# A change to a kernel

A Trainium2 kernel in raw Bass. Each change is traced through the code before it is run; then its result is given, and at the end why.

## The kernel

This version passes the check below. Parts that the changes do not touch are left out, as marked.

~~~python
from contextlib import ExitStack
import numpy as np
import concourse.bass as bass
from concourse import mybir
F32 = mybir.dt.float32
F32R = mybir.dt.float32r
ALU = mybir.AluOpType
ACT = mybir.ActivationFunctionType
AX_X = mybir.AxisListType.X
P = 128
B = 32
NPATCH = 36
NIMG = NPATCH + 1
NTXT = 128
S = NIMG + NTXT
D = 192
DA = D + 1
PD = 768
HID = 768
NH = 12
HD = D // NH
NE = 4
NF = NE + 1
PAIRS = B // 2
KP = PD // P
KH = HID // P
KD = (128, 64)
KA = (128, 65)
EPS = 1e-5
TB = 120
TG = 4
GT = TB * TG
GROUPS = B * S // GT
assert GROUPS * GT == B * S
PXW = NTXT + 64 + S
TILE_OF = (0, 2, 1)
HEAD_SCALE = float(HD) ** -0.5
class Steps:
    def __init__(self, sem, eng):
        self.sem, self.eng, self.base, self.k = sem, eng, 0, 0
    def at(self, base):
        self.base, self.k = base, 0
    def link(self, ins):
        self.k += 1
        ins.then_inc(self.sem, 1)
        self.eng.wait_ge(self.sem, self.base + self.k)
    def link_aggregate(self, ins, pad):
        self.link(ins)
        self.eng.memset(pad, 0.0)
def build_program(nc, a, out):
    ctx = ExitStack()
    def sem(name):
        return ctx.enter_context(nc.semaphore(name))
    def sb(stack, name, shape, dt=F32):
        return stack.enter_context(nc.sbuf_tensor(name, shape, dt))
    h1d = nc.dram_tensor("h1_scratch", [B, S, D], F32, kind="Internal").ap()
    x1d = nc.dram_tensor("x1_scratch", [B, S, D], F32, kind="Internal").ap()
    PS = ctx.enter_context(nc.psum_tensor("PS", [P, 8, 512], F32))
    ident = sb(ctx, "ident", [P, P])
    eps_half = sb(ctx, "minus_half", [P, 8])
    pad = sb(ctx, "pad", [P, 1])
    b1c = sb(ctx, "b1c", [P, NF, KH])
    g2c = sb(ctx, "g2c", [P, 2])
    b2c = sb(ctx, "b2c", [P, 2])
    gwf = sb(ctx, "gwf", [P, 2, NE])
    gbb = sb(ctx, "gbb", [P, NE])
    one = ExitStack()
    wlin = sb(one, "wlin", [P, KP, D])
    lnp_g = sb(one, "lnp_g", [P, KP])
    lnp_b = sb(one, "lnp_b", [P, KP])
    lin_bias = sb(one, "lin_bias", [P, D])
    g2m = sb(one, "g2m", [P, D])
    b2m = sb(one, "b2m", [P, D])
    clsb = sb(one, "clsb", [P, D])
    AT = sb(one, "AT", [P, 2, DA])
    wva = sb(one, "wva", [P, 2, D])
    fg = sb(one, "fg", [P, 2])
    fb = sb(one, "fb", [P, 2])
    wqk = sb(one, "wqk", [P, 2, 6, NH // 3, 32])
    XP = sb(one, "XP", [P, PD])
    XN = sb(one, "XN", [P, PD])
    XNT = sb(one, "XNT", [P, KP, P])
    Y = sb(one, "Y", [P, D])
    Y2 = sb(one, "Y2", [P, D])
    H = sb(one, "H", [P, 3, D])
    XA = sb(one, "XA", [P, 3, DA])
    XAT = sb(one, "XAT", [P, 2, 2, D])
    GS = sb(one, "GS", [P, 2, 2, DA])
    T1 = sb(one, "T1", [P, 2, 2, D])
    PM = sb(one, "PM", [P, 2, 2, D])
    U = sb(one, "U", [P, 3, D])
    Z = sb(one, "Z", [P, 3, D])
    ZT = sb(one, "ZT", [P, 2, 2, D])
    wv = sb(one, "wv", [P, 2, D])
    qkb = sb(one, "qkb", [P, 6])
    vb = sb(one, "vb", [P, D])
    ow = sb(one, "ow", [P, 2, D])
    ob = sb(one, "ob", [P, D])
    UB = sb(one, "UB", [P, 3, D])
    parity = sb(one, "parity", [P, 2])
    qb = sb(one, "qb", [P, 3, 2])
    Q = sb(one, "Q", [P, 3, 2, 2, D])
    K = sb(one, "K", [P, 3, 2, D])
    VX = sb(one, "VX", [P, 2, 2, NH, 32])
    PX = sb(one, "PX", [P, 2, 3, PXW])
    CT = sb(one, "CT", [P, 3, 3 * P])
    rec = sb(one, "rec", [P, 3, NH])
    CN = sb(one, "CN", [P, 3, D])
    CNT = sb(one, "CNT", [P, 2, 3 * P])
    st = sb(one, "st", [P, 5, 3, 6])
    mv = sb(one, "mv", [P, 5, 3, 2])
    ve = sb(one, "ve", [P, 5, 3])
    rs = sb(one, "rs", [P, 5, 3])
    mx = sb(one, "mx", [P, 6, 6])
    nb = sb(one, "nb", [P, 6, 6])
    setup = ExitStack()
    lnp_rep = sb(setup, "lnp_rep", [P, KP, P])
    fb_rep = sb(setup, "fb_rep", [P, 2, P])
    vbT = sb(setup, "vbT", [P, 2, P])
    wqa = sb(setup, "wqa", [P, 2, DA])
    wka = sb(setup, "wka", [P, 2, DA])
    setup.close()
    PT = sb(one, "PT", [P, 6, 3, 2 * D])
    H1 = sb(one, "H1", [P, 3, D])
    X1 = sb(one, "X1", [P, 3, D])
    rb2 = sb(one, "rb2", [1, NF, D])
    rw1 = sb(one, "rw1", [P, NF, 2, HID])
    rw2 = sb(one, "rw2", [P, NF, KH, D])
    one.close()
    two = ctx
    w1r = sb(two, "w1r", [P, NF, 4, HID], F32R)
    w2r = sb(two, "w2r", [P, NF, KH, 2 * D], F32R)
    b2r = sb(two, "b2r", [33, NF, D], F32R)
    ones33 = sb(two, "ones33", [33, TB], F32R)
    onesf = sb(two, "onesf", [33, TB])
    gwr = sb(two, "gwr", [P, 4, NE], F32R)
    tri = sb(two, "tri", [P, NE, NE])
    X = sb(two, "X", [TB, TG, D])
    HH = sb(two, "HH", [TB, TG, D])
    ACC = sb(two, "ACC", [TB, TG, D])
    X2 = sb(two, "X2", [TB, TG, D])
    Z2 = sb(two, "Z2", [TB, TG, D])
    XH = sb(two, "XH", [P, 2, GT], F32R)
    XL = sb(two, "XL", [P, 2, GT], F32R)
    XS = sb(two, "XS", [P, 2, GT], F32R)
    ZF = sb(two, "ZF", [P, 2, GT])
    GF = sb(two, "GF", [P, 3, GT])
    GH = sb(two, "GH", [P, 2, KH, GT], F32R)
    GL = sb(two, "GL", [P, 2, KH, GT], F32R)
# ... lines 150 to 163 left out
    euler = sb(two, "euler", [TB, TG, NE])
    const_in = sem("const_in")
    ident_ready = sem("ident_ready")
    zeroed = sem("zeroed")
    setup_ps = sem("setup_ps")
    setup_dve = sem("setup_dve")
# ... lines 170 to 173 left out
    dve_step = sem("dve_step")
# ... lines 175 to 219 left out
    w2hi_ready = sem("w2hi_ready")
    w2lo_ready = sem("w2lo_ready")
    x_in = sem("x_in")
    hh_in = sem("hh_in")
    actT_ps = sem("actT_ps")
    actT_hi = sem("actT_hi")
# ... lines 226 to 231 left out
    high_ready = sem("high_ready")
    hid_ready = sem("hid_ready")
    down_ps = sem("down_ps")
    down_read = sem("down_read")
    var2_ready = sem("var2_ready")
    rstd2_ready = sem("rstd2_ready")
    z2_ready = sem("z2_ready")
    acc_init = sem("acc_init")
    out_ready = sem("out_ready")
    out_stored = sem("out_stored")
    def probT_views(g):
        u, c = g // 3, g % 3
        t, half = TILE_OF[u // 2], u % 2
        src = PS[:, 4 + g % 2, 0:3 * P]
        dst = PT[:, 3 * half + c, :, :]
        if t < 2:
            return dst[:, :, D * t:D * t + P], src.rearrange("p (h q) -> p h q", h=3)
        return dst.rearrange("p h (b q) -> p h b q", b=2)[:, :, :, P:D], src.rearrange("p (h b q) -> p h b q", h=3, b=2)
    UPS = NF * KH
    DOWNS = NF * TG
    HALF = (range(KH // 2), range(KH // 2, KH))
    def order(more):
        return (1, 0, 2, 3, 4) if more else (1, 2, 3, 4)
    def high_by_act(slot, m):
        return m % 2 == 1
    def place(slot, more):
        return order(more).index(slot) % 2
    block = ctx.enter_context(nc.Block())
    NCONST = 49
    NVEC = 14
    def bc(ap, n):
        return ap.rearrange("(o d) -> o d", o=1).to_broadcast([n, ap.shape[-1]])
    @block.sync
    def _(sp):
        count = [0]
        def const(dst, src):
            sp.dma_start(dst, src).then_inc(const_in, 16)
            count[0] += 1
        sp.wait_ge(zeroed, 6)
        def load_pair(i):
            for b in range(2):
                sp.dma_start(XP[64 * b + 1:64 * b + NIMG, :],
                             a["patches"][bass.ds(2 * i + b, 1)].rearrange("o n d -> (o n) d")).then_inc(patches_in, 16)
            sp.dma_start(H[:, 0:2, :], a["txt"][bass.ds(2 * i, 2)].rearrange("b p d -> p b d")).then_inc(txt_in, 16)
        load_pair(0)
        const(wlin[:, :, :], a["W_lin"].rearrange("(k p) d -> p k d", p=P))
        const(lnp_g[:, :], a["lnp_g"])
        const(lnp_b[:, :], a["lnp_b"])
        const(lin_bias[:, :], bc(a["b_lin"], P))
        for b in range(2):
            const(g2m[64 * b + 1:64 * b + NIMG, :], bc(a["ln2_g"], NPATCH))
            const(b2m[64 * b:64 * b + NIMG, :], a["pos"][0, 0:NIMG, :])
            const(clsb[64 * b + 1:64 * b + NIMG, :], bc(a["ln2_b"], NPATCH))
            const(clsb[64 * b:64 * b + 1, :], a["cls"][0, :, :])
        for w, wname, bname in ((wqa, "Wq", "bq"), (wka, "Wk", "bk")):
            for k in range(2):
                const(w[0:KD[k], k, 0:D], a[wname][P * k:P * k + KD[k], :])
                const(w[0:KD[k], k, D:DA], a[bname][P * k:P * k + KD[k]].rearrange("(p o) -> p o", o=1))
        for k in range(2):
            const(wva[0:KD[k], k, :], a["WvT"][P * k:P * k + KD[k], :])
            const(fg[0:KD[k], k:k + 1], a["f1_g"][P * k:P * k + KD[k]].rearrange("(p o) -> p o", o=1))
            const(fb[0:KD[k], k:k + 1], a["f1_b"][P * k:P * k + KD[k]].rearrange("(p o) -> p o", o=1))
            const(wv[0:KD[k], k, :], a["in_wT"][P * k:P * k + KD[k], 2 * D:3 * D])
            const(ow[0:KD[k], k, :], a["out_wT"][P * k:P * k + KD[k], :])
            for c in range(3):
                for w in range(2):
                    const(wqk[0:KD[k], k, 2 * c + w, :, 0:HD],
                          a["in_wT"][P * k:P * k + KD[k], w * D + 64 * c:w * D + 64 * c + 64]
                          .rearrange("p (j e) -> p j e", e=HD))
        const(wva[64:65, 1, :], a["bv"].rearrange("(o d) -> o d", o=1))
        for j in range(4):
            const(qkb[32 * j:32 * j + HD, :], a["qk_b"][j, :, :])
        const(vb[:, :], bc(a["in_b"][2 * D:3 * D], P))
        const(ob[:, :], bc(a["out_b"], P))
        assert count[0] == NCONST, count
        def store_tile(i, src, dst, done):
            sp.dma_start(dst[bass.ds(2 * i, 2), NIMG:S, :].rearrange("b p d -> p b d"), src[:, 0:2, :]).then_inc(done, 16)
            for b in range(2):
                sp.dma_start(dst[bass.ds(2 * i + b, 1), 0:NIMG, :].rearrange("o n d -> (o n) d"),
                             src[64 * b:64 * b + NIMG, 2, :]).then_inc(done, 16)
        def pair(i, more):
            sp.wait_ge(h1_ready, i + 1)
            store_tile(i, H1, h1d, h1_stored)
            if more:
                load_pair(i + 1)
        def x1_store(i):
            sp.wait_ge(x1_ready, i + 1)
            store_tile(i, X1, x1d, x1_stored)
        pair(0, True)
        nvec = [0]
        def vec(dst, src):
            sp.dma_start(dst, src).then_inc(vec_in, 16)
            nvec[0] += 1
        def load_raw(f):
            s = raw_in[f]
            w1 = a["mlp_w1"] if f == 0 else a["exp_w1"][f - 1]
            w2 = a["mlp_w2"] if f == 0 else a["exp_w2"][f - 1]
            sp.dma_start(rw1[:, f, 0, :], w1[0:P, :]).then_inc(s, 16)
            for r in range(2):
                sp.dma_start(rw1[64 * r:64 * r + 64, f, 1, :], w1[P:D, :]).then_inc(s, 16)
            sp.dma_start(rw2[:, f, :, :], w2.rearrange("(k p) d -> p k d", p=P)).then_inc(s, 16)
        vec(b1c[:, 0, :], a["mlp_b1"])
        vec(b1c[:, 1:NF, :], a["exp_b1"])
# ... lines 335 to 341 left out
        for r in range(2):
            vec(gwf[64 * r:64 * r + 64, 1, :], a["gate_wT"][P:D, :])
        vec(gbb[:, :], bc(a["gate_b"], P))
        for f in range(NF):
            load_raw(f)
        with sp.Fori(0, PAIRS - 2) as i:
            pair(i + 1, True)
            x1_store(i)
        pair(PAIRS - 1, False)
        x1_store(PAIRS - 2)
        x1_store(PAIRS - 1)
        sp.wait_ge(h1_stored, PAIRS * 48 + 1)
        sp.wait_ge(x1_stored, PAIRS * 48 + 1)
        def rows(t, n):
            return t.rearrange("b s d -> (b s) d")[bass.ds(n * GT, GT), :].rearrange("(a p) d -> p a d", p=TB)
        def load_x(n):
            sp.dma_start(X[:, :, :], rows(x1d, n)).then_inc(x_in, 16)
        def load_hh(n):
            sp.dma_start(HH[:, :, :], rows(h1d, n)).then_inc(hh_in, 16)
        def group(n, x_load, hh_load):
            if hh_load:
                sp.wait_ge(acc_init, n + 1)
                load_hh(n + 1)
            if x_load:
                sp.wait_ge(var2_ready, n + 2)
                load_x(n + 2)
            sp.wait_ge(out_ready, n + 1)
            sp.dma_start(rows(out, n), ACC[:, :, :]).then_inc(out_stored, 16)
        load_x(0)
        load_hh(0)
        sp.wait_ge(var2_ready, 1)
        load_x(1)
        with sp.Fori(0, GROUPS - 2) as n:
            group(n, True, True)
        group(GROUPS - 2, False, True)
        group(GROUPS - 1, False, False)
        sp.wait_ge(out_stored, GROUPS * 16 + 1)
        assert nvec[0] == NVEC, nvec
    @block.gpsimd
    def _(pool):
        nc.gpsimd.memset(XP[:, :], 0.0).then_inc(zeroed, 1)
        nc.gpsimd.memset(g2m[:, :], 0.0).then_inc(zeroed, 1)
        nc.gpsimd.memset(b2m[:, :], 0.0).then_inc(zeroed, 1)
        nc.gpsimd.memset(clsb[:, :], 0.0).then_inc(zeroed, 1)
        nc.gpsimd.memset(wqk[:, :, :, :, :], 0.0).then_inc(zeroed, 1)
        nc.gpsimd.memset(qkb[:, :], 0.0).then_inc(zeroed, 1)
        nc.gpsimd.memset(ident[:, :], 0.0).then_inc(ident_ready, 1)
        pool.wait_ge(ident_ready, 1)
        nc.gpsimd.affine_select(out=ident[:, :], in_=ident[:, :], compare_op=ALU.not_equal, fill=1.0, base=0,
                                pattern=[[-1, P]], channel_multiplier=1).then_inc(ident_ready, 1)
        nc.gpsimd.memset(eps_half[:, :], -0.5).then_inc(pool_step, 1)
        nc.gpsimd.memset(XA[:, :, D:DA], 1.0).then_inc(pool_step, 1)
        nc.gpsimd.memset(VX[:, :, :, :, HD:HD + 1], 1.0).then_inc(pool_step, 1)
        nc.gpsimd.memset(VX[:, :, :, :, HD + 1:32], 0.0)
        nc.gpsimd.memset(PX[:, :, :, S:NTXT + 64], 0.0).then_inc(pool_step, 1)
        pool.wait_ge(pool_step, 4)
        pool.wait_ge(attn_const_ready, 1)
        def rstd(base, k, n):
            pool.wait_ge(var_ready, base + k)
            nc.gpsimd.tensor_tensor(rs[:, k - 1, 0:n], ve[:, k - 1, 0:n], eps_half[:, 0:n], ALU.pow).then_inc(rstd_ready, 1)
        def pre(j, x1_before):
            for k, n in ((1, 1), (2, 1), (3, 3), (4, 3), (5, 3)):
                rstd(j * 5, k, n)
            pool.wait_ge(u_ready, j + 1)
            if x1_before is not None:
                pool.wait_ge(x1_ready, x1_before)
            for t in range(3):
                last = nc.gpsimd.tensor_tensor(UB[:, t, :], U[:, t, :], ob[:, :], ALU.add)
            last.then_inc(ub_ready, 1)
        pre(0, None)
        with pool.Fori(0, PAIRS - 1) as i:
            pre(i + 1, i + 1)
        pool.wait_ge(x1_ready, PAIRS)
        nc.gpsimd.memset(onesf[:, :], 1.0).then_inc(phase_done, 1)
        nc.gpsimd.memset(euler[:, :, :], float(np.e))
        nc.gpsimd.memset(tri[:, :, :], 1.0).then_inc(pool_step, 1)
        pool.wait_ge(pool_step, 5)
        nc.gpsimd.affine_select(out=tri[:, :, :], in_=tri[:, :, :], compare_op=ALU.is_gt, fill=0.0, base=0,
                                pattern=[[1, NE], [-1, NE]], channel_multiplier=0).then_inc(pool_step, 1)
        pool.wait_ge(pool_step, 6)
        def rstd2(n):
            pool.wait_ge(var2_ready, n + 1)
            nc.gpsimd.tensor_tensor(rs2[:, :], ve2[:, :], eps_half[0:TB, 0:TG], ALU.pow).then_inc(rstd2_ready, 1)
        def gates_and_acc(n):
            pool.wait_ge(ldiff_ready, n + 1)
            nc.gpsimd.tensor_tensor(lex[:, :, :], euler[:, :, :], ldf[:, :, :], ALU.pow).then_inc(lexp_ready, 1)
            pool.wait_ge(hh_in, n * 16 + 16)
            pool.wait_ge(out_stored, n * 16 + 1)
            nc.gpsimd.tensor_tensor(ACC[:, :, :], X2[:, :, :], HH[:, :, :], ALU.add).then_inc(acc_init, 1)
        rstd2(0)
        with pool.Fori(0, GROUPS - 1) as n:
            gates_and_acc(n)
            rstd2(n + 1)
        gates_and_acc(GROUPS - 1)
    @block.scalar
    def _(act):
        def copy(dst, src, scale=1.0):
            return nc.scalar.activation(dst, src, ACT.Copy, scale=scale)
        act.wait_ge(setup_ps, 1)
        copy(AT[:, 0, :], PS[:, 0, 0:DA], float(D) ** -0.5)
        copy(AT[0:65, 1, :], PS[0:65, 0, DA:2 * DA], float(D) ** -0.5).then_inc(setup_act, 1)
        act.wait_ge(setup_ps, 4)
        copy(vbT[:, 0, :], PS[:, 5, 0:P])
        copy(vbT[0:64, 1, :], PS[0:64, 5, P:2 * P]).then_inc(setup_act, 1)
        def transposed(dst, bank, rows, ready):
            copy(dst[:, 0, :, :], PS[:, bank, 0:2 * D].rearrange("p (b c) -> p b c", b=2))
            copy(dst[0:rows, 1, :, :], PS[0:rows, bank + 1, 0:2 * D].rearrange("p (b c) -> p b c", b=2)).then_inc(ready, 1)
        def exps(i, u):
            act.wait_ge(max_ready, i * 6 + u + 1)
            if u >= 2:
                act.wait_ge(probT_ps, i * 18 + 3 * (u - 2) + 3)
            for c in range(3):
                for r in range(2):
                    to = r * (NTXT + 64)
                    last = nc.scalar.activation(PX[:, u % 2, c, to:to + S], PS[:, 2 * (u % 2) + r, c * S:(c + 1) * S], ACT.Exp,
                                                bias=nb[:, u, 3 * r + c:3 * r + c + 1], scale=HEAD_SCALE)
            last.then_inc(prob_ready, 1)
        def probsT(i, *gs):
            for g in gs:
                act.wait_ge(probT_ps, i * 18 + g + 1)
                copy(*probT_views(g)).then_inc(probT_act_ready, 1)
        def xnT(j):
            act.wait_ge(xnT_ps, j + 1)
            copy(XNT[:, 0:4, :], PS[:, 6, :].rearrange("p (k c) -> p k c", k=4))
            copy(XNT[:, 4:6, :], PS[:, 7, 0:2 * P].rearrange("p (k c) -> p k c", k=2)).then_inc(xnT_ready, 1)
        def xaT(j):
            act.wait_ge(xaT_ps, j + 1)
            transposed(XAT, 6, 65, xaT_ready)
        def lin_mat(j, step):
            dst, w = ((GS, DA), (T1, D), (PM, D))[step]
            for b in range(2):
                act.wait_ge(lin_mat_ps, j * 6 + 2 * step + b + 1)
                copy(dst[:, b, 0, 0:w], PS[:, 6 + b, 0:w])
                copy(dst[0:65, b, 1, 0:w], PS[0:65, 6 + b, w:2 * w]).then_inc(lin_mat_ready, 1)
        def zT(j):
            act.wait_ge(zT_ps, j + 1)
            transposed(ZT, 6, 64, zT_ready)
        def qk(j, ms):
            for m in ms:
                act.wait_ge(qk_ps, j * 6 + m + 1)
                src = PS[:, 6 + m % 2, 0:2 * D].rearrange("p (b c) -> p b c", b=2)
                if m % 2 == 0:
                    for r in range(2):
                        last = nc.scalar.activation(Q[:, m // 2, r, :, :], src, ACT.Identity, bias=qb[:, m // 2, r:r + 1],
                                                    scale=parity[:, r:r + 1])
                else:
                    last = nc.scalar.activation(K[:, m // 2, :, :], src, ACT.Identity, bias=qkb[:, m:m + 1], scale=1.0)
                last.then_inc(qk_ready, 1)
        def contextsT(i, b):
            act.wait_ge(ctxT_ps, i * 2 + b + 1)
            src = PS[:, 2 * b, 0:2 * D].rearrange("p (c q) -> p c q", c=2)
            copy(CT[:, 0:2, P * b:P * b + P], src[:, :, 0:P])
            copy(CT[:, 0:2, 2 * P + 64 * b:2 * P + 64 * b + 64], src[:, :, P:D]).then_inc(ctxT_ready, 1)
        def normedT(i):
            act.wait_ge(cnT_ps, i + 1)
            copy(CNT[:, 0, :], PS[:, 0, 0:3 * P])
            copy(CNT[0:64, 1, :], PS[0:64, 1, 0:3 * P]).then_inc(cnT_ready, 1)
        def w1_high(f):
            if f == 0:
                act.wait_ge(v_ready, PAIRS)
                act.wait_ge(ub_ready, PAIRS)
            act.wait_ge(raw_in[f], 64)
            for k in range(2):
                last = copy(w1r[:, f, 2 * k, :], rw1[:, f, k, :])
            last.then_inc(w1hi_ready, 1)
        def w2_high(f):
            copy(w2r[:, f, :, 0:D], rw2[:, f, :, :]).then_inc(w2hi_ready, 1)
# ... lines 509 to 538 left out
        body(None, 0)
        with act.Fori(0, PAIRS - 1) as i:
            body(i, i + 1)
        body(PAIRS - 1, None)
        act.wait_ge(x1_ready, PAIRS)
        nc.scalar.activation(ones33[:, :], ident[0:33, 0:TB], ACT.Copy, scale=0.0, bias=1.0).then_inc(phase_done, 1)
        act.wait_ge(phase_done, 3)
        w2_high(0)
        w1_high(NF - 1)
        for f in range(1, NF):
            w2_high(f)
        def split_high(n, which):
            act.wait_ge(actT_ps, n * 2 + which + 1)
            if which == 0:
                copy(XH[:, which, :], PS[:, 0, 0:GT])
                copy(XS[0:64, which, :], PS[0:64, 1, 0:GT]).then_inc(actT_hi, 1)
                return
            for k, high in ((0, XH[:, which, :]), (1, XS[0:64, which, :])):
                for to in (ZF[0:KD[k], k, :], high):
                    last = nc.scalar.activation(to, PS[0:KD[k], k, 0:GT], ACT.Identity,
                                                bias=b2c[0:KD[k], k:k + 1], scale=g2c[0:KD[k], k:k + 1])
            last.then_inc(actT_hi, 1)
        def gelus(base, slot, at, ms=range(KH)):
            for m in ms:
                act.wait_ge(up_ps, base + m + 1)
                act.wait_ge(hid_ready, base + m + 1)
                nc.scalar.activation(GF[:, m % 3, :], PS[:, 2 + m % 2, 0:GT], ACT.Gelu,
                                     bias=b1c[:, slot, m:m + 1], scale=1.0).then_inc(gelu_ready, 1)
                if high_by_act(slot, m):
                    act.wait_ge(gelu_ready, base + m + 1 + 2)
                    copy(GH[:, at, m, :], GF[:, m % 3, :]).then_inc(high_ready, 1)
        def group(n, more):
            gelus(n * UPS + KH, 1, 0, HALF[0])
            if more:
                split_high(n + 1, 0)
            gelus(n * UPS + KH, 1, 0, HALF[1])
            for turn, slot in list(enumerate(order(more)))[1:]:
                gelus(n * UPS + KH + turn * KH, slot, turn % 2)
            if more:
                split_high(n + 1, 1)
        split_high(0, 0)
        gelus(0, 0, 0)
        split_high(0, 1)
        with act.Fori(0, GROUPS - 1) as n:
            group(n, True)
        group(GROUPS - 1, False)
    @block.vector
    def _(dve):
        steps = Steps(dve_step, dve)
        tt, ts, cp = nc.vector.tensor_tensor, nc.vector.tensor_scalar, nc.vector.tensor_copy
        stt = nc.vector.scalar_tensor_tensor
        for j in range(4):
            for r in range(2):
                last = nc.vector.memset(parity[32 * j:32 * j + 32, r:r + 1], float(j % 2 == r))
        steps.link(last)
        dve.wait_ge(const_in, NCONST * 16)
        cp(lnp_rep[:, :, :], lnp_b[:, :].unsqueeze(2).to_broadcast([P, KP, P]))
        cp(fb_rep[:, 0, :], fb[:, 0:1].to_broadcast([P, P]))
        cp(fb_rep[0:64, 1, :], fb[0:64, 1:2].to_broadcast([64, P])).then_inc(setup_dve, 1)
        tt(b2m[:, :], b2m[:, :], clsb[:, :], ALU.add)
        dve.wait_ge(setup_ps, 3)
        tt(lin_bias[:, :], lin_bias[:, :], PS[:, 2, 0:D], ALU.add)
        tt(qkb[:, :], qkb[:, :], PS[:, 3, 0:6], ALU.add)
        tt(vb[:, :], vb[:, :], PS[:, 4, 0:D], ALU.add).then_inc(setup_dve, 1)
        for k in range(KP):
            ts(wlin[:, k, :], wlin[:, k, :], lnp_g[:, k:k + 1], None, ALU.mult)
        for k in range(2):
            r = KD[k]
            ts(wqk[0:r, k, :, :, :], wqk[0:r, k, :, :, :], fg[0:r, k:k + 1], None, ALU.mult)
            ts(wv[0:r, k, :], wv[0:r, k, :], fg[0:r, k:k + 1], None, ALU.mult)
        dve.wait_ge(setup_ps, 5)
        steps.link(tt(ob[:, :], ob[:, :], PS[:, 6, 0:D], ALU.add))
        dve.wait_ge(pool_step, 4)
        tt(qb[:, :, :], qkb[:, :].rearrange("p (c w) -> p c w", w=2)[:, :, 0:1].to_broadcast([P, 3, 2]),
           parity[:, :].unsqueeze(1).to_broadcast([P, 3, 2]), ALU.mult)
        nc.vector.memset(mx[:, 0, 0:1], 0.0).then_inc(h1_stored, 1)
# ... lines 615 to 617 left out
        def stats(j, k, src, n, wide=False):
            for t in range(2 if wide else n):
                last = nc.vector.bn_stats(st[:, k - 1, t, :], src(t))
            steps.link_aggregate(last, pad[:, 0:1])
            for t in range(n):
                last = nc.vector.bn_aggr(mv[:, k - 1, t, :], st[:, k - 1, 0:2, :] if wide else st[:, k - 1, t, :])
            steps.link(last)
            ts(ve[:, k - 1, 0:n], mv[:, k - 1, 0:n, 1], EPS, None, ALU.add).then_inc(var_ready, 1)
        def normed(j, k, src, dst, n):
            dve.wait_ge(rstd_ready, j * 5 + k)
            for t in range(n):
                last = ts(dst(t), src(t), mv[:, k - 1, t, 0:1], rs[:, k - 1, t:t + 1], ALU.subtract, ALU.mult)
            return last
        def patch_stats(j):
            dve.wait_ge(patches_in, j * 32 + 32)
            stats(j, 1, lambda c: XP[:, c * PD // 2:(c + 1) * PD // 2], 1, True)
        def patch_normed(j):
            normed(j, 1, lambda t: XP[:, :], lambda t: XN[:, :], 1).then_inc(xn_ready, 1)
        def token_stats(j):
            dve.wait_ge(tok_ps, j + 1)
            steps.link(tt(Y[:, :], PS[:, 6, 0:D], lin_bias[:, :], ALU.add))
            stats(j, 2, lambda t: Y[:, :], 1)
        def tokens(j):
            dve.wait_ge(rstd_ready, j * 5 + 2)
            steps.link(stt(Y2[:, :], Y[:, :], mv[:, 1, 0, 0:1], g2m[:, :], ALU.subtract, ALU.mult))
            steps.link(stt(H[:, 2, :], Y2[:, :], rs[:, 1, 0:1], b2m[:, :], ALU.mult, ALU.add))
            dve.wait_ge(txt_in, j * 16 + 16)
            stats(j, 3, lambda t: H[:, t, :], 3)
        def lin_in(j):
            normed(j, 3, lambda t: H[:, t, :], lambda t: XA[:, t, 0:D], 3).then_inc(xa_ready, 1)
        def lin_out(j):
            dve.wait_ge(lin_ps, j + 1)
            dve.wait_ge(h1_stored, j * 48 + 1)
            tt(H1[:, 0:2, :], PS[:, 6, 0:2 * D].rearrange("p (t d) -> p t d", t=2), H[:, 0:2, :], ALU.add)
            tt(H1[:, 2, :], PS[:, 7, 0:D], H[:, 2, :], ALU.add).then_inc(h1_ready, 1)
            dve.wait_ge(h1_ready, j + 1)
            stats(j, 4, lambda t: H1[:, t, :], 3)
        def u_stats(j, ub_before):
            if ub_before is not None:
                dve.wait_ge(ub_ready, ub_before)
            normed(j, 4, lambda t: H1[:, t, :], lambda t: U[:, t, :], 3).then_inc(u_ready, 1)
            dve.wait_ge(u_ready, j + 1)
            stats(j, 5, lambda t: U[:, t, :], 3)
        def z_out(j):
            normed(j, 5, lambda t: U[:, t, :], lambda t: Z[:, t, :], 3).then_inc(z_ready, 1)
        def values(j):
            dve.wait_ge(v_ps, j + 1)
            cp(VX[:, 0, :, :, 0:HD], PS[:, 6, 0:2 * D].rearrange("p (b h e) -> p b h e", b=2, h=NH))
            for r in range(2):
                dst = VX[64 * r:64 * r + NIMG, 1, :, :, 0:HD].rearrange("p b (g r) e -> p (b g) r e", r=2)[:, :, r, :]
                src = PS[0:NIMG, 7, 0:2 * D].rearrange("p (g r e) -> p g r e", r=2, e=HD)[:, :, r, :]
                last = cp(dst, src)
            last.then_inc(v_ready, 1)
        def maxima(i, u):
            dve.wait_ge(score_ps, i * 6 + u + 1)
            src = PS[:, 2 * (u % 2):2 * (u % 2) + 2, 0:3 * S].rearrange("p a (s k) -> p a s k", s=3)
            steps.link(nc.vector.tensor_reduce(mx[:, u, :].rearrange("p (a s) -> p a s", a=2), src, AX_X, ALU.max))
            ts(nb[:, u, :], mx[:, u, :], -HEAD_SCALE, None, ALU.mult).then_inc(max_ready, 1)
        def probsT(i, *gs):
            for g in gs:
                dve.wait_ge(probT_ps, i * 18 + g + 1)
                cp(*probT_views(g)).then_inc(probT_dve_ready, 1)
        def contextsT(i):
            dve.wait_ge(ctxT_ps, i * 2 + 2)
            src = PS[:, 1, 0:2 * D].rearrange("p (b q) -> p b q", b=2)
            cp(CT[:, 2, 0:2 * P].rearrange("p (b q) -> p b q", b=2), src[:, :, 0:P])
            cp(CT[:, 2, 2 * P:3 * P].rearrange("p (b q) -> p b q", b=2), src[:, :, P:D]).then_inc(ctxT2_ready, 1)
        def contexts(i):
            for t in range(3):
                dve.wait_ge(ctx_ps, i * 3 + t + 1)
                src = PS[:, 3 + t, 0:NH * 32].rearrange("p (h e) -> p h e", h=NH)
                steps.link(nc.vector.reciprocal(rec[:, t, :], src[:, :, HD]))
                tt(CN[:, t, :].rearrange("p (h e) -> p h e", h=NH), src[:, :, 0:HD],
                   rec[:, t, :].unsqueeze(2).to_broadcast([P, NH, HD]), ALU.mult).then_inc(ctx_ready, 1)
        def x1_out(i):
            dve.wait_ge(proj_ps, i + 1)
            dve.wait_ge(ub_ready, i + 1)
            dve.wait_ge(x1_stored, i * 48 + 1)
            tt(X1[:, 0:2, :], PS[:, 2, 0:2 * D].rearrange("p (t d) -> p t d", t=2), UB[:, 0:2, :], ALU.add)
            tt(X1[:, 2, :], PS[:, 3, 0:D], UB[:, 2, :], ALU.add).then_inc(x1_ready, 1)
        def w1_low(f):
            dve.wait_ge(w1hi_ready, f + 1)
            for k in range(2):
                last = tt(w1r[:, f, 2 * k + 1, :], rw1[:, f, k, :], w1r[:, f, 2 * k, :].bitcast(F32), ALU.subtract)
            last.then_inc(w1lo_ready, 1)
        def w2_low(f):
            dve.wait_ge(w2hi_ready, f + 1)
            tt(w2r[:, f, :, D:2 * D], rw2[:, f, :, :], w2r[:, f, :, 0:D].bitcast(F32), ALU.subtract).then_inc(w2lo_ready, 1)
        def body(i, j):
            core, pre = i is not None, j is not None
# ... lines 708 to 739 left out
        before = steps.base + steps.k
        N_STEPS = 22
# ... lines 742 to 764 left out
        cp(den[:, 3:4], ident[0:TB, 0:1]).then_inc(out_stored, 1)
        def split_low(n, which):
            dve.wait_ge(actT_hi, n * 2 + which + 1)
            full = (ZF[:, 0, :], ZF[0:64, 1, :]) if which else (PS[:, 0, 0:GT], PS[0:64, 1, 0:GT])
            tt(XL[:, which, :], full[0], XH[:, which, :].bitcast(F32), ALU.subtract)
            tt(XS[64:P, which, :], full[1], XS[0:64, which, :].bitcast(F32), ALU.subtract).then_inc(actT_ready, 1)
        highs = [0]
        highs_base = lambda: highs_before[0]
        highs_before = [0]
        def hidden(base, slot, at, ms=range(KH)):
            for m in ms:
                if high_by_act(slot, m):
                    highs[0] += 1
                    dve.wait_ge(high_ready, highs_base() + highs[0])
                else:
                    dve.wait_ge(gelu_ready, base + m + 1 + 2)
                    steps.link(cp(GH[:, at, m, :], GF[:, m % 3, :]))
                tt(GL[:, at, m, :], GF[:, m % 3, :], GH[:, at, m, :].bitcast(F32),
                   ALU.subtract).then_inc(hid_ready, 1)
        def accumulate(base, slot):
            for t in range(TG):
                dve.wait_ge(down_ps, base + t + 1)
                w = comb[:, t, slot - 1:slot]
                steps.link(stt(ACC[:, t, :], PS[0:TB, 4 + t, 0:D], w, ACC[:, t, :], ALU.mult, ALU.add))
                last = stt(ACC[:, t, :], PS[0:TB, 4 + t, D:2 * D], w, ACC[:, t, :], ALU.mult, ALU.add)
                last.then_inc(down_read, 1)
                if slot == NF - 1 and t == TG - 1:
                    dve.wait_ge(down_read, base + TG + 4)
                    cp(den[:, 0:1], den[:, 1:2]).then_inc(out_ready, 1)
# ... lines 794 to 806 left out
        def x2_normed(n):
            dve.wait_ge(rstd2_ready, n + 1)
            for t in range(TG):
                last = ts(Z2[:, t, :], X2[:, t, :], mv2[:, t, 0:1], rs2[:, t:t + 1], ALU.subtract, ALU.mult)
            last.then_inc(z2_ready, 1)
# ... lines 812 to 823 left out
        def gate_weights(n):
            steps.link(tt(eqm[:, :, :, :], eqm[:, :, :, :],
                          tri[0:TB, :, :].unsqueeze(1).to_broadcast([TB, TG, NE, NE]), ALU.mult))
            steps.link(tt(gtm[:, :, :, :], gtm[:, :, :, :], eqm[:, :, :, :], ALU.add))
            steps.link(nc.vector.tensor_reduce(rank[:, :, :], gtm[:, :, :, :], AX_X, ALU.add))
            dve.wait_ge(lexp_ready, n + 1)
            steps.link(stt(gex[:, :, :], rank[:, :, :], 2.0, lex[:, :, :], ALU.is_lt, ALU.mult))
            steps.link(nc.vector.tensor_reduce(den[:, :], gex[:, :, :], AX_X, ALU.add))
            steps.link(nc.vector.reciprocal(den[:, :], den[:, :]))
            steps.link(tt(comb[:, :, :], gex[:, :, :], den[:, :].unsqueeze(2).to_broadcast([TB, TG, NE]), ALU.mult))
# ... lines 834 to 878 left out
    def _(pe):
        def mm(o, l, r, start=True, stop=True):
            return nc.tensor.matmul(o, l, r, start=start, stop=stop)
        def tr(o, x, rows=P):
            return nc.tensor.transpose(o, x, ident[0:rows, 0:rows])
        pe.wait_ge(const_in, NCONST * 16)
        pe.wait_ge(ident_ready, 2)
        for m in range(2):
# ... lines 887 to 900 left out
        tr(PS[:, 5, 0:P], vb[:, 0:P])
        tr(PS[0:64, 5, P:2 * P], vb[:, P:D]).then_inc(setup_ps, 1)
        pe.wait_ge(setup_act, 2)
        for k in range(2):
            last = mm(PS[:, 6, 0:D], vbT[0:KD[k], k, :], ow[0:KD[k], k, :], k == 0, k == 1)
        last.then_inc(setup_ps, 1)
        pe.wait_ge(attn_const_ready, 1)
        def transpose_set(x, bank, rows, ps):
            for k in range(2):
                w = rows[k]
                o = PS[0:w, bank + k, 0:2 * D].rearrange("p (b c) -> p b c", b=2)
                for b in range(2):
                    tr(o[:, b, 0:P], x[:, b, P * k:P * k + w])
                last = tr(o[:, :, P:D], x[:, 2, P * k:P * k + w])
            last.then_inc(ps, 1)
# ... lines 916 to 947 left out
        def patches_T(j, core):
            pe.wait_ge(xn_ready, j + 1)
            if core:
                pe.wait_ge(v_ready, j)
            for k in range(KP):
                last = tr(PS[:, 6 + k // 4, P * (k % 4):P * (k % 4) + P], XN[:, P * k:P * k + P])
            last.then_inc(xnT_ps, 1)
        def patch_tokens(j):
            pe.wait_ge(xnT_ready, j + 1)
            for k in range(KP):
                last = mm(PS[:, 6, 0:D], XNT[:, k, :], wlin[:, k, :], k == 0, k == KP - 1)
            last.then_inc(tok_ps, 1)
        def tokens_T(j):
            pe.wait_ge(xa_ready, j + 1)
            transpose_set(XA, 6, KA, xaT_ps)
        def lin_gram(j):
            pe.wait_ge(xaT_ready, j + 1)
            for b in range(2):
                for m in range(2):
                    o = PS[0:KA[m], 6 + b, m * DA:(m + 1) * DA]
                    mm(o, XA[:, b, P * m:P * m + KA[m]], XA[:, b, :], True, False)
                    last = mm(o, XA[64 * b:64 * b + NIMG, 2, P * m:P * m + KA[m]], XA[64 * b:64 * b + NIMG, 2, :], False, True)
                last.then_inc(lin_mat_ps, 1)
        def lin_product(j, step):
            for b in range(2):
                pe.wait_ge(lin_mat_ready, j * 6 + 2 * step + b + 1)
                for m in range(2):
                    for k in range(2):
                        l = (GS[0:KA[k], b, k, P * m:P * m + KA[m]], AT[0:KA[k], k, P * m:P * m + KA[m]])[step]
                        r = (wva[0:KA[k], k, :], T1[0:KA[k], b, k, :])[step]
                        last = mm(PS[0:KA[m], 6 + b, m * D:(m + 1) * D], l, r, k == 0, k == 1)
                last.then_inc(lin_mat_ps, 1)
        def lin_tokens(j):
            for b in range(2):
                pe.wait_ge(lin_mat_ready, j * 6 + 5 + b)
                for k in range(2):
                    mm(PS[:, 6, b * D:(b + 1) * D], XAT[0:KA[k], k, b, 0:P], PM[0:KA[k], b, k, :], k == 0, k == 1)
            for b in range(2):
                for k in range(2):
                    last = mm(PS[64 * b:64 * b + 64, 7, 0:D], XAT[0:KA[k], k, b, P:D], PM[0:KA[k], b, k, :], k == 0, k == 1)
            last.then_inc(lin_ps, 1)
        def z_T(j):
            pe.wait_ge(z_ready, j + 1)
            transpose_set(Z, 6, KD, zT_ps)
        def queries_keys(j, ms):
            for m in ms:
                if m == 0:
                    pe.wait_ge(zT_ready, j + 1)
                if m >= 2:
                    pe.wait_ge(qk_ready, j * 6 + m - 1)
                for k in range(2):
                    last = mm(PS[:, 6 + m % 2, 0:2 * D], wqk[0:KD[k], k, m, :, :], ZT[0:KD[k], k, :, :], k == 0, k == 1)
                last.then_inc(qk_ps, 1)
        def values(j):
            pe.wait_ge(qk_ready, j * 6 + 6)
            for b in range(2):
                for k in range(2):
                    mm(PS[:, 6, b * D:(b + 1) * D], ZT[0:KD[k], k, b, 0:P], wv[0:KD[k], k, :], k == 0, k == 1)
                for k in range(2):
                    last = mm(PS[0:NIMG, 7, b * D:(b + 1) * D], ZT[0:KD[k], k, b, P:P + NIMG], wv[0:KD[k], k, :], k == 0, k == 1)
            last.then_inc(v_ps, 1)
        def contexts_T(i, b):
# ... lines 1010 to 1013 left out
            for c in range(3):
                bank, col = (2 * b, c * D) if c < 2 else (1, b * D)
                for k in range(2):
                    for j in range(4):
                        half, r = j // 2, j % 2
                        rows = slice(0, P) if k == 0 else slice(64 * r, 64 * r + NIMG)
                        last = mm(PS[32 * j:32 * j + 32, bank, col:col + D], VX[rows, k, b, 4 * c + j, :],
                                  PT[rows, 3 * half + c, r if k == 0 else 2, D * b:D * b + D], k == 0, k == 1)
            last.then_inc(ctxT_ps, 1)
        def contexts(i):
            pe.wait_ge(ctxT_ready, i * 2 + 2)
            pe.wait_ge(ctxT2_ready, i + 1)
            for t in range(3):
                for c in range(3):
                    last = tr(PS[:, 3 + t, P * c:P * c + P], CT[:, c, P * t:P * t + P])
                last.then_inc(ctx_ps, 1)
        def normed_T(i):
            for t in range(3):
                pe.wait_ge(ctx_ready, i * 3 + t + 1)
                for k in range(2):
                    last = tr(PS[0:KD[k], k, P * t:P * t + P], CN[:, t, P * k:P * k + KD[k]])
            last.then_inc(cnT_ps, 1)
        def project(i):
            pe.wait_ge(cnT_ready, i + 1)
            for t in range(3):
                o = PS[:, 2, t * D:(t + 1) * D] if t < 2 else PS[:, 3, 0:D]
                for k in range(2):
                    last = mm(o, CNT[0:KD[k], k, P * t:P * t + P], ow[0:KD[k], k, :], k == 0, k == 1)
            last.then_inc(proj_ps, 1)
        def body(i, j):
# ... lines 1044 to 1080 left out
        def transpose_group(x, ps):
            for t in range(TG):
                for k in range(2):
                    last = tr(PS[0:KD[k], k, TB * t:TB * t + TB], x[:, t, P * k:P * k + KD[k]], TB)
            last.then_inc(ps, 1)
        def up(base, slot, ms=range(KH)):
            which = int(slot > 0)
            xh, xl, xs = XH[:, which, :], XL[:, which, :], XS[:, which, :]
            for m in ms:
                o = PS[:, 2 + m % 2, 0:GT]
# ... lines 1091 to 1096 left out
                mm(o, w[0:64, 3, :], xs[0:64, :], False, True).then_inc(up_ps, 1)
        def down(base, up_base, slot, at):
            for t in range(TG):
                bank = PS[0:TB, 4 + t, :]
                if t == 0:
                    pe.wait_ge(hid_ready, up_base + KH + 3)
                pe.wait_ge(down_read, base + t + 1)
                for k in range(KH):
                    mm(bank[:, 0:2 * D], GH[:, at, k, TB * t:TB * t + TB], w2r[:, slot, k, :], k == 0, False)
                    mm(bank[:, 0:D], GL[:, at, k, TB * t:TB * t + TB], w2r[:, slot, k, 0:D], False, False)
                mm(bank[:, 0:D], ones33[:, :], b2r[:, slot, :], False, True).then_inc(down_ps, 1)
        def gate(n):
            pe.wait_ge(actT_ready, n * 2 + 2)
            for t in range(TG):
                o = PS[0:TB, 0, GT + NE * t:GT + NE * t + NE]
                cols = slice(TB * t, TB * t + TB)
                mm(o, XH[:, 1, cols], gwr[:, 0, :], True, False)
                mm(o, XL[:, 1, cols], gwr[:, 0, :], False, False)
                mm(o, XH[:, 1, cols], gwr[:, 1, :], False, False)
                mm(o, XS[:, 1, cols], gwr[:, 2, :], False, False)
                last = mm(o, XS[0:64, 1, cols], gwr[0:64, 3, :], False, True)
            last.then_inc(gate_ps, 1)
# ... lines 1119 to 1139 left out
        pe.wait_ge(x_in, 16)
        transpose_group(X, actT_ps)
        pe.wait_ge(w1lo_ready, NF)
        pe.wait_ge(w2lo_ready, NF)
        pe.wait_ge(out_stored, 1)
        pe.wait_ge(actT_ready, 1)
        up(0, 0)
        down(0, 0, 0, 0)
        pe.wait_ge(z2_ready, 1)
        transpose_group(Z2, actT_ps)
        with pe.Fori(0, GROUPS - 1) as n:
            group(n, True)
        group(GROUPS - 1, False)
    ctx.close()
_RENAMED = {
    "txt": "txt", "lnp_g": "L0_tok_ln1_g", "lnp_b": "L0_tok_ln1_b", "W_lin": "L0_tok_W_lin", "b_lin": "L0_tok_b_lin",
    "ln2_g": "L0_tok_ln2_g", "ln2_b": "L0_tok_ln2_b", "pos": "L0_tok_pos_embedding", "cls": "L0_tok_cls_token",
    "Wq": "L0_attn_Wq", "bq": "L0_attn_bq", "Wk": "L0_attn_Wk", "bk": "L0_attn_bk", "bv": "L0_attn_bv",
    "f1_g": "L0_ffn_ln1_g", "f1_b": "L0_ffn_ln1_b", "in_b": "L0_ffn_in_b", "out_b": "L0_ffn_out_b",
    "mlp_w1": "L0_ffn_mlp_w1", "mlp_b1": "L0_ffn_mlp_b1", "mlp_w2": "L0_ffn_mlp_w2", "mlp_b2": "L0_ffn_mlp_b2",
    "f2_g": "L0_ffn_ln2_g", "f2_b": "L0_ffn_ln2_b", "gate_b": "L0_ffn_gate_b",
    "exp_w1": "L0_ffn_exp_w1", "exp_b1": "L0_ffn_exp_b1", "exp_w2": "L0_ffn_exp_w2", "exp_b2": "L0_ffn_exp_b2",
}
_TRANSPOSED = {"WvT": "L0_attn_Wv", "in_wT": "L0_ffn_in_w", "out_wT": "L0_ffn_out_w", "gate_wT": "L0_ffn_gate_w"}
def kernel(**inputs):
    import numpy as _np
    import concourse.bacc as _bacc
    from concourse import mybir as _mybir
    from concourse.bass_utils import run_bass_kernel_spmd as _run
    nc = _bacc.Bacc("TRN2", target_bir_lowering=False, num_devices=1)
    laid = {name: _np.ascontiguousarray(inputs[source]) for name, source in _RENAMED.items()}
    laid |= {name: _np.ascontiguousarray(_np.asarray(inputs[source]).T) for name, source in _TRANSPOSED.items()}
    for name in ("lnp_g", "lnp_b", "mlp_b1"):
        laid[name] = _np.ascontiguousarray(laid[name].reshape(-1, 128).T)
    laid["exp_b1"] = _np.ascontiguousarray(laid["exp_b1"].reshape(4, -1, 128).transpose(2, 0, 1))
    laid["qk_b"] = _np.ascontiguousarray(laid["in_b"][0:384].reshape(2, 3, 4, 16).transpose(2, 3, 1, 0)).reshape(4, 16, 6)
    x = _np.asarray(inputs["x"]).reshape(32, 3, 6, 16, 6, 16)
    laid["patches"] = _np.ascontiguousarray(x.transpose(0, 2, 4, 3, 5, 1)).reshape(32, 36, 768)
    arrays, args = {}, {}
    for name, v in laid.items():
        arrays[f"in_{name}"] = v
        args[name] = nc.dram_tensor(f"in_{name}", v.shape, _mybir.dt.from_np(v.dtype), kind="ExternalInput").ap()
    out = nc.dram_tensor("out", (32, 165, 192), _mybir.dt.from_np(_np.dtype("float32")), kind="ExternalOutput").ap()
    build_program(nc, args, out)
    r = _run(nc, [arrays], core_ids=[0])
    return r.results[0]["out"]
~~~

## The check

Each version is built for the chip and then run in the instruction-level simulator with its race detector on. The run must end, and the outputs must be finite and agree with the reference within bounds. A version can fail by a data race, a semaphore race, a deadlock, NaN or inf, wrong values, a read of memory that it has not written, or a refusal by the build. The simulator fills memory that was never written with NaN and refuses most reads of bytes that still belong to an earlier tile.

## Change 1, to the kernel above

~~~diff
--- before.py
+++ after.py
@@ -35,6 +35,11 @@
 PXW = NTXT + 64 + S
 TILE_OF = (0, 2, 1)
 HEAD_SCALE = float(HD) ** -0.5
+CONST_COLS = (("wlin", (KP, D)), ("lnp_g", (KP,)), ("lnp_b", (KP,)), ("wqa", (2, DA)), ("wka", (2, DA)),
+              ("wqk", (2, 6, NH // 3, 32)), ("wv", (2, D)), ("fg", (2,)), ("fb", (2,)),
+              ("lin_bias", (D,)), ("g2m", (D,)), ("b2m", (D,)), ("clsb", (D,)), ("qkb", (6,)), ("vb", (D,)), ("wva", (2, D)),
+              ("ob", (D,)))
+CONST_W = sum(int(np.prod(shape)) for _, shape in CONST_COLS)
 class Steps:
     def __init__(self, sem, eng):
         self.sem, self.eng, self.base, self.k = sem, eng, 0, 0
@@ -65,18 +70,18 @@
     gwf = sb(ctx, "gwf", [P, 2, NE])
     gbb = sb(ctx, "gbb", [P, NE])
     one = ExitStack()
-    wlin = sb(one, "wlin", [P, KP, D])
-    lnp_g = sb(one, "lnp_g", [P, KP])
-    lnp_b = sb(one, "lnp_b", [P, KP])
-    lin_bias = sb(one, "lin_bias", [P, D])
-    g2m = sb(one, "g2m", [P, D])
-    b2m = sb(one, "b2m", [P, D])
-    clsb = sb(one, "clsb", [P, D])
+    consts = sb(one, "consts", [P, CONST_W])
+    runs, at = {}, 0
+    for name, shape in CONST_COLS:
+        n = int(np.prod(shape))
+        runs[name] = consts[:, at:at + n]
+        at += n
+    wlin = runs["wlin"].rearrange("p (k d) -> p k d", k=KP)
+    wqk = runs["wqk"].rearrange("p (k m j e) -> p k m j e", k=2, m=6, j=NH // 3)
+    wqa, wka, wv, wva = (runs[name].rearrange("p (k d) -> p k d", k=2) for name in ("wqa", "wka", "wv", "wva"))
+    lnp_g, lnp_b, fg, fb = (runs[name] for name in ("lnp_g", "lnp_b", "fg", "fb"))
+    lin_bias, g2m, b2m, clsb, qkb, vb, ob = (runs[name] for name in ("lin_bias", "g2m", "b2m", "clsb", "qkb", "vb", "ob"))
     AT = sb(one, "AT", [P, 2, DA])
-    wva = sb(one, "wva", [P, 2, D])
-    fg = sb(one, "fg", [P, 2])
-    fb = sb(one, "fb", [P, 2])
-    wqk = sb(one, "wqk", [P, 2, 6, NH // 3, 32])
     XP = sb(one, "XP", [P, PD])
     XN = sb(one, "XN", [P, PD])
     XNT = sb(one, "XNT", [P, KP, P])
@@ -91,11 +96,6 @@
     U = sb(one, "U", [P, 3, D])
     Z = sb(one, "Z", [P, 3, D])
     ZT = sb(one, "ZT", [P, 2, 2, D])
-    wv = sb(one, "wv", [P, 2, D])
-    qkb = sb(one, "qkb", [P, 6])
-    vb = sb(one, "vb", [P, D])
-    ow = sb(one, "ow", [P, 2, D])
-    ob = sb(one, "ob", [P, D])
     UB = sb(one, "UB", [P, 3, D])
     parity = sb(one, "parity", [P, 2])
     qb = sb(one, "qb", [P, 3, 2])
@@ -104,6 +104,7 @@
     VX = sb(one, "VX", [P, 2, 2, NH, 32])
     PX = sb(one, "PX", [P, 2, 3, PXW])
     CT = sb(one, "CT", [P, 3, 3 * P])
+    ow = sb(one, "ow", [P, 2, D])
     rec = sb(one, "rec", [P, 3, NH])
     CN = sb(one, "CN", [P, 3, D])
     CNT = sb(one, "CNT", [P, 2, 3 * P])
@@ -117,8 +118,6 @@
     lnp_rep = sb(setup, "lnp_rep", [P, KP, P])
     fb_rep = sb(setup, "fb_rep", [P, 2, P])
     vbT = sb(setup, "vbT", [P, 2, P])
-    wqa = sb(setup, "wqa", [P, 2, DA])
-    wka = sb(setup, "wka", [P, 2, DA])
     setup.close()
     PT = sb(one, "PT", [P, 6, 3, 2 * D])
     H1 = sb(one, "H1", [P, 3, D])
@@ -253,57 +252,28 @@
     def order(more):
         return (1, 0, 2, 3, 4) if more else (1, 2, 3, 4)
     def high_by_act(slot, m):
-        return m % 2 == 1
+        return slot == 0
     def place(slot, more):
         return order(more).index(slot) % 2
     block = ctx.enter_context(nc.Block())
-    NCONST = 49
+    NCONST = 4
     NVEC = 14
     def bc(ap, n):
         return ap.rearrange("(o d) -> o d", o=1).to_broadcast([n, ap.shape[-1]])
     @block.sync
     def _(sp):
-        count = [0]
-        def const(dst, src):
-            sp.dma_start(dst, src).then_inc(const_in, 16)
-            count[0] += 1
-        sp.wait_ge(zeroed, 6)
+        sp.wait_ge(zeroed, 1)
         def load_pair(i):
             for b in range(2):
                 sp.dma_start(XP[64 * b + 1:64 * b + NIMG, :],
                              a["patches"][bass.ds(2 * i + b, 1)].rearrange("o n d -> (o n) d")).then_inc(patches_in, 16)
             sp.dma_start(H[:, 0:2, :], a["txt"][bass.ds(2 * i, 2)].rearrange("b p d -> p b d")).then_inc(txt_in, 16)
+        half = sum(int(np.prod(shape)) for _, shape in CONST_COLS[:7])
+        for run in (slice(0, half), slice(half, CONST_W)):
+            sp.dma_start(consts[:, run], a["attn_const"][:, run]).then_inc(const_in, 16)
+        for k in range(2):
+            sp.dma_start(ow[0:KD[k], k, :], a["out_wT"][P * k:P * k + KD[k], :]).then_inc(const_in, 16)
         load_pair(0)
-        const(wlin[:, :, :], a["W_lin"].rearrange("(k p) d -> p k d", p=P))
-        const(lnp_g[:, :], a["lnp_g"])
-        const(lnp_b[:, :], a["lnp_b"])
-        const(lin_bias[:, :], bc(a["b_lin"], P))
-        for b in range(2):
-            const(g2m[64 * b + 1:64 * b + NIMG, :], bc(a["ln2_g"], NPATCH))
-            const(b2m[64 * b:64 * b + NIMG, :], a["pos"][0, 0:NIMG, :])
-            const(clsb[64 * b + 1:64 * b + NIMG, :], bc(a["ln2_b"], NPATCH))
-            const(clsb[64 * b:64 * b + 1, :], a["cls"][0, :, :])
-        for w, wname, bname in ((wqa, "Wq", "bq"), (wka, "Wk", "bk")):
-            for k in range(2):
-                const(w[0:KD[k], k, 0:D], a[wname][P * k:P * k + KD[k], :])
-                const(w[0:KD[k], k, D:DA], a[bname][P * k:P * k + KD[k]].rearrange("(p o) -> p o", o=1))
-        for k in range(2):
-            const(wva[0:KD[k], k, :], a["WvT"][P * k:P * k + KD[k], :])
-            const(fg[0:KD[k], k:k + 1], a["f1_g"][P * k:P * k + KD[k]].rearrange("(p o) -> p o", o=1))
-            const(fb[0:KD[k], k:k + 1], a["f1_b"][P * k:P * k + KD[k]].rearrange("(p o) -> p o", o=1))
-            const(wv[0:KD[k], k, :], a["in_wT"][P * k:P * k + KD[k], 2 * D:3 * D])
-            const(ow[0:KD[k], k, :], a["out_wT"][P * k:P * k + KD[k], :])
-            for c in range(3):
-                for w in range(2):
-                    const(wqk[0:KD[k], k, 2 * c + w, :, 0:HD],
-                          a["in_wT"][P * k:P * k + KD[k], w * D + 64 * c:w * D + 64 * c + 64]
-                          .rearrange("p (j e) -> p j e", e=HD))
-        const(wva[64:65, 1, :], a["bv"].rearrange("(o d) -> o d", o=1))
-        for j in range(4):
-            const(qkb[32 * j:32 * j + HD, :], a["qk_b"][j, :, :])
-        const(vb[:, :], bc(a["in_b"][2 * D:3 * D], P))
-        const(ob[:, :], bc(a["out_b"], P))
-        assert count[0] == NCONST, count
         def store_tile(i, src, dst, done):
             sp.dma_start(dst[bass.ds(2 * i, 2), NIMG:S, :].rearrange("b p d -> p b d"), src[:, 0:2, :]).then_inc(done, 16)
             for b in range(2):
@@ -380,11 +350,6 @@
     @block.gpsimd
     def _(pool):
         nc.gpsimd.memset(XP[:, :], 0.0).then_inc(zeroed, 1)
-        nc.gpsimd.memset(g2m[:, :], 0.0).then_inc(zeroed, 1)
-        nc.gpsimd.memset(b2m[:, :], 0.0).then_inc(zeroed, 1)
-        nc.gpsimd.memset(clsb[:, :], 0.0).then_inc(zeroed, 1)
-        nc.gpsimd.memset(wqk[:, :, :, :, :], 0.0).then_inc(zeroed, 1)
-        nc.gpsimd.memset(qkb[:, :], 0.0).then_inc(zeroed, 1)
         nc.gpsimd.memset(ident[:, :], 0.0).then_inc(ident_ready, 1)
         pool.wait_ge(ident_ready, 1)
         nc.gpsimd.affine_select(out=ident[:, :], in_=ident[:, :], compare_op=ALU.not_equal, fill=1.0, base=0,
@@ -1161,6 +1126,31 @@
     "exp_w1": "L0_ffn_exp_w1", "exp_b1": "L0_ffn_exp_b1", "exp_w2": "L0_ffn_exp_w2", "exp_b2": "L0_ffn_exp_b2",
 }
 _TRANSPOSED = {"WvT": "L0_attn_Wv", "in_wT": "L0_ffn_in_w", "out_wT": "L0_ffn_out_w", "gate_wT": "L0_ffn_gate_w"}
+def attention_constants(np_, v):
+    f = np_.zeros
+    c = {name: f((128,) + shape, np_.float32) for name, shape in CONST_COLS}
+    c["wlin"][:] = v["W_lin"].reshape(KP, 128, D).transpose(1, 0, 2)
+    c["lnp_g"][:], c["lnp_b"][:] = v["lnp_g"], v["lnp_b"]
+    for name, source in (("lin_bias", v["b_lin"]), ("vb", v["in_b"][2 * D:3 * D]), ("ob", v["out_b"])):
+        c[name][:] = source
+    for b in range(2):
+        c["g2m"][64 * b + 1:64 * b + NIMG] = v["ln2_g"]
+        c["b2m"][64 * b:64 * b + NIMG] = v["pos"][0, 0:NIMG]
+        c["clsb"][64 * b + 1:64 * b + NIMG] = v["ln2_b"]
+        c["clsb"][64 * b] = v["cls"].reshape(-1)
+    for k in range(2):
+        rows, n = slice(128 * k, 128 * k + KD[k]), KD[k]
+        for name, w, bias in (("wqa", "Wq", "bq"), ("wka", "Wk", "bk")):
+            c[name][0:n, k, 0:D], c[name][0:n, k, D] = v[w][rows], v[bias][rows]
+        c["wva"][0:n, k] = v["WvT"][rows]
+        c["wv"][0:n, k] = v["in_wT"][rows, 2 * D:3 * D]
+        c["fg"][0:n, k], c["fb"][0:n, k] = v["f1_g"][rows], v["f1_b"][rows]
+        for which in range(2):
+            c["wqk"][0:n, k, which::2, :, 0:HD] = v["in_wT"][rows, which * D:(which + 1) * D].reshape(n, 3, 4, HD)
+    c["wva"][64, 1] = v["bv"]
+    for j in range(4):
+        c["qkb"][32 * j:32 * j + HD] = v["qk_b"][j]
+    return np_.ascontiguousarray(np_.concatenate([c[name].reshape(128, -1) for name, _ in CONST_COLS], axis=1))
 def kernel(**inputs):
     import numpy as _np
     import concourse.bacc as _bacc
@@ -1175,6 +1165,10 @@
     laid["qk_b"] = _np.ascontiguousarray(laid["in_b"][0:384].reshape(2, 3, 4, 16).transpose(2, 3, 1, 0)).reshape(4, 16, 6)
     x = _np.asarray(inputs["x"]).reshape(32, 3, 6, 16, 6, 16)
     laid["patches"] = _np.ascontiguousarray(x.transpose(0, 2, 4, 3, 5, 1)).reshape(32, 36, 768)
+    laid["attn_const"] = attention_constants(_np, laid)
+    for name in ("lnp_g", "lnp_b", "W_lin", "b_lin", "ln2_g", "ln2_b", "pos", "cls", "Wq", "bq", "Wk", "bk", "bv", "f1_g", "f1_b",
+                 "in_b", "out_b", "WvT", "in_wT", "qk_b"):
+        del laid[name]
     arrays, args = {}, {}
     for name, v in laid.items():
         arrays[f"in_{name}"] = v
~~~

### Trace

1. Hunks in order.
   - `CONST_COLS` and `CONST_W` are added: 17 runs of columns.
   - One SBUF tensor `consts` replaces `wlin`, `lnp_g`, `lnp_b`, `lin_bias`, `g2m`, `b2m`, `clsb`, `wva`, `fg`, `fb`, `wqk`, `wv`, `qkb`, `vb`, `ob`, `wqa` and `wka`.
   - `ow` moves to after `CT`, and `wqa`/`wka` leave the `setup` stack.
   - `high_by_act` becomes `slot == 0`.
   - `NCONST` goes from 49 to 4, SP waits `zeroed` at 1, and four const DMAs come before `load_pair(0)`.
   - Five Pool memsets are removed.
   - `attention_constants` is added on the host, and 20 inputs are deleted.

2. Widths. The first seven runs are wlin 1152, lnp_g 6, lnp_b 6, wqa 386, wka 386, wqk 1536 and wv 384, so `half` = 3856. The rest are fg 2, fb 2, four of 192, qkb 6, vb 192, wva 384 and ob 192, so `CONST_W` = 5402 (21608 bytes). The two slices cover every column once. Each view is a contiguous run, so `wqk[0:KD[k], k, m, :, :]` keeps its 128 adjacent elements and the partition stays dim 0. Every offset is a multiple of 4 bytes.

3. Does every old byte still get its value? `wqk` is zero except `[0:n, k, which::2, :, 0:16]`, filled from columns `which*D + 64c + 16j + e` by `reshape(n, 3, 4, HD)`. That is the old `2 * c + w` mapping. `g2m`, `b2m`, `clsb` and `qkb` start as host zeros, which replaces the memsets. Row `64*b` of `clsb` gets cls and of `b2m` gets pos row 0, as before. `wva[64, 1]` gets bv. `wqa[..., D]` gets the bias. `lnp_g` is already (128, 6) when packed. `qk_b[j]` is (16, 6) and fits rows `32*j:32*j+16`. The values agree.

4. Semaphores of the load. `const_in` receives 2 + 2 increments of 16, which is 64 = `NCONST * 16`. DVE and PE wait for that full value, so intermediate counts do not matter. The Trainium skill's DMA page says a full count is what shows all data landed. The memsets of `g2m` and the others are gone, so nothing else initialises `consts` and no DMA has to follow them. `zeroed` ends at 1 and the SP wait is 1. XP is the only buffer left that needs zeroing before its DMA, and its memset carries that increment.

5. Deleted inputs. The printed SP code now reads `attn_const`, `out_wT`, `patches`, `txt`, the mlp and expert weights, `mlp_b1` and `exp_b1`, and `gate_wT` and `gate_b`; all are kept. The `in_b` use for `qk_b` and the packing both come before the `del`. Lines 335 to 341 are left out; they are the second phase's vectors.

6. Space. Phase one in bytes, the sizes simply added up: `consts` 21608, then `AT` to 23152, `XNT` 32368, `H` 36208, `XAT` 41596, `GS` 44684, `T1` 47756, `PM` 50828, `ZT` 58508, `UB` 60812, `Q` 70060, `CT` 93988, `ow` 95524, and the small tiles 101932. In the same sum `PT` ends at 129580, `H1` 131884, `X1` 134188, `rb2` 138028, `rw1` 168748 and `rw2` 191788. Phase two ends near 195008 plus small tiles. Both stay well under about 208 KiB.

7. Does moving the layout put live data under `w1r`? Each f takes 12288 bytes. f = 0 to 3 covers 0 to 49152, which now holds `consts`, `AT`, XP through `T1`, and part of `PM`. `w1_high` waits `v_ready` at `PAIRS` and `ub_ready` at `PAIRS`. The first follows the last `v_ps`, so it comes after all token, linear-attention and q/k work. The second follows the last Pool read of `ob`. f = 4 covers 49152 to 61440, including `UB` and the first bytes of `Q`; it is written after `act.wait_ge(x1_ready, PAIRS)` and `phase_done` 3.

8. `ow` is read by `project` until the last `proj_ps`. Left inside `consts`, it would have lain under an early `w1r` slice. At about 94,000 to 95,600 it lies under `w2r` (61440 to 107520), which is written only after `phase_done`. The move closes this.

9. Overlays higher up. `H1` and `X1` (about 129,700 to 134,300) now lie under `XH` and `XL`. These are written after `x_in`, and SP issues `load_x(0)` only after `h1_stored` and `x1_stored` reach `PAIRS * 48 + 1`. `XS` part 0 (135488 to 137408) now lies over `rb2` (about 134,300 to 138,100); it used to lie over `rw1[:, 0]`. ACT writes it in `split_high(0, 0)`, after PE's transposes. The reader of `rb2` is in an omitted part. A DVE reader there would be ordered with this write only by an edge that is not printed. ACT first runs `w1_high(NF - 1)` and five `w2_high` copies, so the write comes late in time. This stays a residual risk and not a finding.

10. `high_by_act`, producer side. `gelus(0, 0, 0)` now makes six `high_ready` increments (m = 0 to 5) instead of three. In a `more` group only slot 0 makes six; slots 1 to 4 make none. The last group makes none. `hidden` uses the same function, so its increments of `highs[0]` match one for one. For slot 0, m = 0, ACT waits `gelu_ready` at base+1+2, copies `GF[:, 0]` to `GH`, and DVE waits for that copy before the `GL` subtraction.

11. GF reuse. ACT rewrites `GF[:, m % 3]` after `hid_ready` base+m+1. With the 3-count offset that `down` also uses (`up_base + KH + 3`), hidden m-3 has finished. That subtraction follows both the DVE copy (`steps.link`) and the ACT copy (`high_ready`). The wait closes both cases.

12. GH reuse against PE. For slots 1 to 4, DVE now writes `GH` at odd m just before writing `GL` at the same m, and `down` reads both, so the protection `GL` had covers it. For slot 0 in a `more` group, `place` gives at = 1, last used by turn 3 of the previous group. Its `down` has a whole turn's PE work between it and this turn's `up_ps`, and matmuls complete in order. In the prologue at = 0 is a first use after `phase_done`.

13. Counts over loop trips. Links from `hidden` change from 15 to 24 per `more` group, from 12 to 24 in the last group, and from 3 to 0 in the prologue. High copies change from 15 to 6 per `more` group. DVE's loop bases for `steps` and `highs_before` are in lines left out. `N_STEPS = 22` is set before the phase-two helpers and belongs to the pair loop. `highs_base` is a lambda over a mutable cell and `before` is taken from `steps.base + steps.k`, which is the form of counted bases. The printed lines show no fixed base.

14. Weighing. The packed constants match in value, count and lifetime, and `ow` was taken out of the early overlay. The riskiest new access is the ACT write of `w1r[:, 0..1]` over the packed `consts`, closed by `act.wait_ge(v_ready, PAIRS)` and `act.wait_ge(ub_ready, PAIRS)`. What remains are the unseen `rb2` reader and the unseen loop bases. The forecast is a pass.

Verdict before the run: it passes the check (chance of passing: 74 in 100).

### Result

The version failed with a data race.

~~~text
RaceCondition: Single-core race (core 0)
WRITE(XS) without proper synchronization with prior op READ(rb2) which is DVE instruction #1354, but this WRITE is only synchronized with DVE instructions through #1352.
Prior Instruction I-1432 : DVE TensorTensor wait:S[dve_step]>=356 out=[dt.float32r@b2r_set+30720:[[960, 1], [1, 960]]] in=[dt.float32@rb2_set:[[960, 1], [1, 960]], dt.float32@b2r_set:[[960, 1], [1, 960]]] op=AluOpType.subtract 
Current Instruction I-670 : ACT Activation out=[dt.float32r@XS_set:[[960, 64], [1, 480]]] in=[dt.float32@PS_set+512:[[4096, 64], [1, 480]], 0, 1, 0] func=ActivationFunctionType.Copy  update:S[actT_hi]++1
~~~

## Trying a fix

Step 9 found it. DVE #1354, I-1432, reads `rb2`; ACT's I-670 writes `XS` but is ordered only through DVE #1352. Allocating `rb2` after `rw2` puts it under DVE-written `GL`; `XS` returns over `rw1[:, 0]`, and the `XL` overlap disappears as well.

~~~diff
--- before.py
+++ after.py
@@ -123,7 +123,7 @@
     H1 = sb(one, "H1", [P, 3, D])
     X1 = sb(one, "X1", [P, 3, D])
-    rb2 = sb(one, "rb2", [1, NF, D])
     rw1 = sb(one, "rw1", [P, NF, 2, HID])
     rw2 = sb(one, "rw2", [P, NF, KH, D])
+    rb2 = sb(one, "rb2", [1, NF, D])
     one.close()
     two = ctx
~~~

`rw1` becomes about 134,300 to 165,000, `rw2` ends near 188,000 and `rb2` near 191,900, the same total. `GL` is first written in `hidden`, by the engine that reads `rb2`. `XS` again covers `rw1[:, 0]`, as in the passing kernel, and `GH` writes follow PE's waits for `w1lo_ready` and `w2lo_ready`. The main risk is a second fault in the unprinted loop bases after the `high_by_act` change. Chance of passing: 85 in 100.

The patched version passed the check.

The run confirms that moving `rb2` removes the reported overlap; the patched version was not run on a chip. The patch cures the fault by placement, adds no wait and keeps all of change 1 and the space total. `GL` follows the `rb2` reads in DVE's own order, behind later `steps.link` waits of DVE. That ACT's `XS` write over `rw1[:, 0]` follows `w1_low(0)` rests on left-out lines.

## Why change 1 failed

Moving `wqa` and `wka` out of the closed `setup` stack raised `PT` and later tiles by about 3,000 bytes. Before, `rb2` ended below `XS` part 0, so that pair needed no wait. The Trainium skill's overview gives the rule: engines run in parallel, ordered only by semaphores. The hazard is real on a chip; whether ACT's seven earlier large copies would hide it there is unclear.

The trace in hindsight. Step 9 reached the exact pair and computed the right ranges, then let it go: "the write comes late in time" and "This stays a residual risk and not a finding." Time spent in `w1_high(NF - 1)` and five `w2_high` copies orders nothing between ACT and DVE.

The printed code narrows the reader down. `b2r` (107520–111360) lies over `PT` (about 102,000–129,700), so its rows can be filled only after phase one. Pool's printed phase-two code never touches `b2r`, the printed ACT code after `phase_done` does not either, and PE cannot write SBUF. That points to DVE, after `phase_done`, and no later printed ACT wait before `split_high(0, 0)` names a DVE increment of that stretch.

Step 14 then named the `w1r` overlay as the riskiest access, although its waits were printed and closed it. The doubt over the loop bases in step 13 did not come true: the patched version leaves them and the new `high_by_act` as they were and passes.

To carry over. When a change shifts overlaid SBUF allocations, recompute every new overlap and require that the compute engines' writes of the new tile are ordered after every read and write of the old tile on the shared bytes, by a semaphore wait or, within one engine, by a wait or an explicit drain, or place the tiles so that they do not overlap; a long run of work on one engine is no such edge.
